# A change to a kernel

A Trainium2 kernel in Tile. Each change is traced through the code before it is run; then its result is given, and at the end why.

## The inputs

From the reference program:

~~~python
kernel_name = 'mk_gnn_ffn_d2_gnn_r16_b8f389'
~~~

The reference program's inputs, by name, type and shape:

~~~text
x: float32 [3125, 256]
src: int32 [100000]
dst: int32 [100000]
edge_weight: float32 [100000]
L0_gnn_weight: float32 [5, 256, 256]
L0_gnn_w_ih: float32 [768, 256]
L0_gnn_w_hh: float32 [768, 256]
L0_gnn_b_ih: float32 [768]
L0_gnn_b_hh: float32 [768]
L0_ffn_W1: float32 [256, 1024]
L0_ffn_b1: float32 [1024]
L0_ffn_Wg: float32 [1024, 8]
L0_ffn_bg: float32 [8]
L0_ffn_Wd: float32 [8, 1024, 256]
L0_ffn_bd: float32 [8, 256]
L1_gnn_W: float32 [8, 256, 32]
L1_gnn_a: float32 [8, 160]
L1_ffn_gate_w: float32 [256, 16]
L1_ffn_gate_b: float32 [16]
L1_ffn_w1: float32 [16, 256, 512]
L1_ffn_b1: float32 [16, 512]
L1_ffn_w2: float32 [16, 512, 256]
L1_ffn_b2: float32 [16, 256]
L1_ffn_gamma: float32 [256]
L1_ffn_beta: float32 [256]
~~~

## The kernel

This version passes the check below. Parts that the changes do not touch are left out, as marked.

~~~python
from contextlib import ExitStack
import concourse.bass as bass
import concourse.tile as tile
from concourse import mybir
from concourse._compat import with_exitstack
F32 = mybir.dt.float32
F32R = mybir.dt.float32r
BF = mybir.dt.bfloat16
I32 = mybir.dt.int32
AF = mybir.ActivationFunctionType
ALU = mybir.AluOpType
AX = mybir.AxisListType
# ... lines 13 to 15 left out
P = 128
# ... lines 17 to 19 left out
NT = 25
NP = NT * P
# ... lines 22 to 24 left out
NCS = 832
# ... lines 26 to 38 left out
HID = 1024
# ... lines 40 to 46 left out
NI = 2 * NT
NS = MT1 * 2
EX = GEXP
def split(nc, hi, lo, v):
    nc.scalar.copy(hi, v)
    nc.vector.tensor_tensor(lo, v, hi.bitcast(F32), ALU.subtract)
# ... lines 53 to 79 left out
def tables(keep,tc,dram,src_c,dst_c,w_c,src_r,tab,rec,ident,loads,first,also):
# ... lines 81 to 92 left out
    before=cp.tile([P,P],F32,name="before")
    nc.vector.tensor_scalar(before,ti,0.0,None,op0=ALU.is_gt)
# ... lines 95 to 111 left out
    with tc.tile_pool(name="tp0",bufs=1) as tp:
# ... lines 113 to 147 left out
    wk=st.enter_context(tc.tile_pool(name="twk",bufs=2))
    pa=st.enter_context(tc.tile_pool(name="tpa",bufs=2,space=PSUM))
    ended=[]
    def adjacency():
        mk0=wk.tile([P,2],F32,name="mk0",bufs=1); nc.vector.memset(mk0,0.0)
# ... lines 153 to 158 left out
        def sums(k,same,nxt):
            b=k//8
            if k%8==0: B[b,"s"]=pa.tile([P,16,3],F32,name="sums")
            for i in range(2):
                ops=[(same[j][:,(2+i)*P:(3+i)*P],2*k+j) for j in range(i,2)]
                if nxt: ops+=[(nxt[j][:,i*P:(i+1)*P],2*k+2+j) for j in range(2)]
                for n,(l,c) in enumerate(ops):
                    nc.tensor.matmul(B[b,"s"][:,k%8*2+i],l,w3[:,c],start=(n==0),stop=(n==len(ops)-1))
        def scatter(b):
            nonlocal turn
            vals=wk.tile([P,16],F32,name="vals",bufs=NBT)
            nc.vector.tensor_reduce(vals,B.pop((b,"s")),AX.X,ALU.add)
            mk=B.pop((b,"m"))
            tt=wk.tile([P,16],F32,name="tt")
            v=lambda x: x.rearrange("p (w a) -> p w a",a=4)
            nc.vector.scalar_tensor_tensor(v(tt),v(mk),0.0,spare[:,None,:].to_broadcast([P,4,4]),op0=ALU.is_equal,op1=ALU.mult)
            idx=wk.tile([P,16],I32,name="idx",bufs=NBT)
# ... lines 176 to 190 left out
        for k in range(NC//2):
            if k%8==0: B[k//8,"m"]=wk.tile([P,16],F32,name="mk",bufs=3)
            mk=B[k//8,"m"][:,k%8*2:k%8*2+2]
            cnt=wk.tile([P,2],F32,name="cnt")
            same=[]
            for i in range(2):
                c=2*k+i; n=(3+i)*P
                t=wk.tile([P,n],BF,name=f"same{i}",bufs=3)
# ... lines 199 to 215 left out
    def onehots(pool,c0,n,na,hi):
        lo=pool.tile([P,n,P],BF,name="lo")
        if na:
# ... lines 219 to 221 left out
            nc.scalar.activation(lo[:,0:na],d,AF.Relu,bias=1.0,scale=-1.0)
        if na<n:
            nc.vector.tensor_tensor(lo[:,na:],niob[:,None,:].to_broadcast([P,n-na,P]),nlo[:,c0+na:c0+n,None].to_broadcast([P,n-na,P]),ALU.is_equal)
        if hi is not None:
            nc.vector.tensor_tensor(hi,iob[:,None,0:NT].to_broadcast([P,16,NT]),hib[:,c0:c0+16,None].to_broadcast([P,16,NT]),ALU.is_equal)
        return lo
    tot=pn.tile([P,NT],F32,name="num")
    base=cp.tile([P,NT],F32,name="base")
    def counts(first):
        with tc.tile_pool(name="tcn",bufs=3) as cn:
            ops=[]
            for c0 in range(0,NC,8):
                yield
                if c0%16==0: hi=cn.tile([P,16,NT],BF,name="hi")
                lo=onehots(cn,c0,8,5,None if c0%16 else hi)
                yield
                for a in ops: nc.tensor.matmul(*a[:3],start=(a[3]==0),stop=(a[3]==NC-1))
                ops=[(tot,lo[:,i],hi[:,c0%16+i],c0+i) for i in range(8)]
                next(first,None)
                yield
            for a in ops: nc.tensor.matmul(*a[:3],start=(a[3]==0),stop=(a[3]==NC-1))
            yield
    def bases():
        with tc.tile_pool(name="tb",bufs=1) as tb:
# ... lines 246 to 261 left out
    slot=cp.tile([P,NC],F32,name="slot")
    cnt2=cp.tile([P,NC],F32,name="cnt2")
    f=lambda t: t.rearrange("p n c -> p (n c)")
    def ranks(rk,p1,also):
        def lows(lo,c0,a,b):
            nc.vector.tensor_tensor(lo[:,a:b],niob[:,None,:].to_broadcast([P,b-a,P]),nlo[:,c0+a:c0+b,None].to_broadcast([P,b-a,P]),ALU.is_equal)
        def begin(b):
            c0=b*16
            lo=rk.tile([P,16,P],BF,name="lo"); hi=rk.tile([P,16,NT],BF,name="hi",bufs=3)
            d=rk.tile([P,RA,P],BF,name="d")
            for i in range(RA): nc.scalar.activation(d[:,i],iob,AF.Abs,bias=nlo[:,c0+i:c0+i+1])
            nc.scalar.activation(lo[:,0:RA],d,AF.Relu,bias=1.0,scale=-1.0)
            lows(lo,c0,RA,RA+3)
            yield
            nc.vector.tensor_tensor(hi,iob[:,None,0:NT].to_broadcast([P,16,NT]),hib[:,c0:c0+16,None].to_broadcast([P,16,NT]),ALU.is_equal)
            yield
            lows(lo,c0,RA+3,RA+6)
            yield
            lows(lo,c0,RA+6,16)
            yield
            num=pn.tile([P,16,NT],F32,name="num")
            for i in range(16): nc.tensor.matmul(num[:,i],lo[:,i],hi[:,i],start=True,stop=True)
            nc.scalar.copy(cnc[:,:,1:17].rearrange("p n c -> p c n"),num)
            nxt.append((lo,hi))
# ... lines 286 to 301 left out
        def finish(b,g,ct,hi):
            c0=b*16
            gm=rk.tile([P,16,NT],F32,name="gm",bufs=1)
            nc.vector.tensor_tensor(gm,g,hi,ALU.mult)
# ... lines 306 to 316 left out
        for b in range(NBT):
            c0=b*16
            lo,hi=nxt.pop(0)
# ... lines 320 to 323 left out
            def rank(q):
# ... lines 325 to 331 left out
                for i in range(4): nc.tensor.transpose(tp[:,i],lo[:,q*4+i],identb)
# ... lines 333 to 369 left out
            last=finish(b,g,ct,hi)
# ... lines 371 to 377 left out
    with tc.manual_schedule(engines={mybir.EngineType.PE,mybir.EngineType.DVE}):
        next(pairs,None)
        with gpr, tc.tile_pool(name="gprp",bufs=2,space=PSUM) as prp:
# ... lines 381 to 384 left out
        with tc.tile_pool(name="gno",bufs=2) as pre, tc.tile_pool(name="rwk",bufs=2) as rk, tc.tile_pool(name="tps",bufs=1,space=PSUM) as p1:
# ... lines 386 to 405 left out
class Gated:
# ... lines 407 to 462 left out
    def run(self,tab,order,x1,xn1):
# ... lines 464 to 492 left out
        def make_gates(l,c0,wd,pa):
# ... lines 494 to 504 left out
            def prod(o,ih,hh):
                ps=pp.tile([P,512],F32,name="pg",bufs=3)
                ops=[]
                for on,w,v in ((hh,whh,S["hh"]),(ih,V,S["ag"])):
                    if on: ops+=[(w[a],v[b],k) for k in range(KF) for a,b in ((0,0),(0,1),(1,0))]
                for n,(w,v,k) in enumerate(ops):
                    nc.tensor.matmul(ps[:,0:wd],w[:,k,o*P:(o+1)*P],v[:,k,0:wd],start=(n==0),stop=(n==len(ops)-1))
# ... lines 512 to 568 left out
        live=[]
# ... lines 570 to 580 left out
                    at=ga.tile([P,TB,512],F32R,name="at",bufs=3)[:,0:nb,0:wd]
# ... lines 582 to 614 left out
        self.before=pool.tile([P,P],BF,name=f"be{name}")
        nc.vector.tensor_scalar(self.before,ti,0.0,None,op0=ALU.is_gt)
# ... lines 617 to 630 left out
        at=fw.tile([P,8,E],F32,name="at")[:,0:n]
# ... lines 632 to 693 left out
def ffn0(tc,xn,W1,b1,Wg,bg,Wd,bd,yt,pall,ident,down,dram,beside):
# ... lines 695 to 697 left out
    hd=dram.tile([NP,HID],F32,name="hd")
    xn3=xn.rearrange("(t p) d -> p t d",p=P)
    hd3=hd.rearrange("(t p) d -> p t d",p=P)
    Wdh=fp.tile([P,GEXP,KH,D],F32R,name="Wdh"); Wdl=fp.tile([P,GEXP,KH,D],F32R,name="Wdl")
    with tc.tile_pool(name="f1c",bufs=1,reuse_waits="tile") as fc:
# ... lines 703 to 708 left out
      with tc.tile_pool(name="f1",bufs=2,reuse_waits="tile") as fw, tc.tile_pool(name="f1p",bufs=2,space=PSUM,reuse_waits="tile") as pp:
# ... lines 710 to 808 left out
    with tc.tile_pool(name="f2a",bufs=1,reuse_waits="tile") as fa, tc.tile_pool(name="f2ap",bufs=1,space=PSUM,reuse_waits="tile") as pp:
# ... lines 810 to 815 left out
    with tc.tile_pool(name="f2",bufs=2,reuse_waits="tile") as fw, tc.tile_pool(name="f2p",bufs=2,space=PSUM,reuse_waits="tile") as pp:
        aside=beside()
        def rows(m):
            hr=fw.tile([P,HID],F32,name="hr",bufs=4)
            nc.gpsimd.indirect_dma_start(out=hr,out_offset=None,in_=hd[:,:],in_offset=bass.IndirectOffsetOnAxis(ap=idg[:,m:m+1],axis=0))
# ... lines 821 to 831 left out
            py=pp.tile([P,D],F32,name="py")
# ... lines 833 to 847 left out
class Nodes:
# ... lines 849 to 852 left out
    def setup(self):
        tc,nc=self.tc,self.tc.nc
        with tc.tile_pool(name="np0",bufs=1,reuse_waits="tile") as pool:
# ... lines 856 to 875 left out
    def run(self,x1,yt,ysc,pall,x2,tab_d,hs_hi,hs_lo,ident):
# ... lines 877 to 879 left out
        with tc.tile_pool(name="n1",bufs=2,reuse_waits="tile") as fw, tc.tile_pool(name="n1p",bufs=3,space=PSUM,reuse_waits="tile") as pp:
# ... lines 881 to 931 left out
BC = 16
NB = NCS // BC
GB = BC // 2
RD = ()
HY = (1, 3)
class Edges:
    def __init__(self,tc,pool,dram,g1_a):
# ... lines 939 to 953 left out
        self.c0r=cp.tile([1,NB],F32,name="c0r")
# ... lines 955 to 971 left out
    def setup(self,keep,rec,recw,ident):
# ... lines 973 to 976 left out
        rsl=dram.tile([NB,P,P],F32,name="rsl")
        esl=dram.tile([NB,P,P],F32,name="esl")
        cfl=dram.tile([NCS],F32,name="cfl")
        cbl=dram.tile([NCS],F32,name="cbl")
        ohl=dram.tile([NB,2,P],F32,name="ohl")
        self.til,self.lol,self.rsl,self.esl,self.cfl,self.cbl,self.ohl=til,lol,rsl,esl,cfl,cbl,ohl
        with tc.tile_pool(name="ep",bufs=1,reuse_waits="tile") as ep, tc.tile_pool(name="epp",bufs=2,space=PSUM,reuse_waits="tile") as epp:
            rc=ep.tile([P,NCS],I32,name="rc")
            q=nc.sync.dma_start(rc,rec.rearrange("(p c) t -> p (c t)",p=P))
            for j in recw: tc.add_manual_dep(q.ins,j.name,SYNC(),reason="the edges by source")
            yield
            srf=ep.tile([P,NCS],F32,name="srf")
            self.dsti=keep.tile([P,NCS],I32,name="dsti"); self.lof=keep.tile([P,NCS],F32,name="lof")
            nc.vector.tensor_single_scalar(self.dsti,rc,(1<<SH)-1,op=ALU.bitwise_and)
            lof=self.lof
            self.sources(rc,srf,lof)
            edge=ep.tile([1,P],F32,name="edge_"); nc.vector.memset(edge,-5.0)
            nc.sync.dma_start(lin[None,0:P],edge)
            nc.sync.dma_start(lin[None,NSL+P:NSL+2*P],edge)
            for dst,srct,off in ((lin,srf,P),(lol,lof,0)):
                for b in range(0,NCS,P):
                    n=min(P,NCS-b)
                    ps=epp.tile([P,P],F32,name="tp0")
                    nc.tensor.transpose(ps[0:n,:],srct[:,b:b+n],ident)
                    rw=ep.tile([P,P],BF if dst is lol else F32,name="rwl" if dst is lol else "rw",bufs=3)
                    nc.scalar.copy(rw[0:n,:],ps[0:n,:])
                    nc.sync.dma_start(dst[off+b*P:off+(b+n)*P].rearrange("(a b) -> a b",b=P),rw[0:n,:])
                    yield
        with tc.tile_pool(name="eq",bufs=1,reuse_waits="tile") as ep:
            Q=104; S8=NCS//Q
            cur=ep.tile([Q,S8,P],F32,name="cur")
            nc.sync.dma_start(cur,lin[P:P+NSL].rearrange("(q s p) -> q s p",s=S8,p=P))
            for shift,lt,ct in ((-1,rsl,cfl),(1,esl,cbl)):
                oth=ep.tile([Q,S8,P],F32,name="oth")
                nc.sync.dma_start(oth,lin[P+shift:P+shift+NSL].rearrange("(q s p) -> q s p",s=S8,p=P))
                f=oth
                nc.vector.tensor_tensor(f,cur,oth,ALU.not_equal)
                nc.vector.tensor_scalar_mul(f,f,-BIG)
                lv=lt.rearrange("b (j q h) p -> j q b h p",j=4,q=4)
                for s8 in range(S8):
                    for hf in range(2):
                        nc.sync.dma_start(lv[s8%4,hf*2+s8//4],f[hf::2,s8,None,:].to_broadcast([NB,HEADS,P]))
                    yield
                m=ep.tile([Q,S8],F32,name="m_",bufs=2)
                nc.vector.tensor_reduce(m,f,AX.X,ALU.min)
                nc.sync.dma_start(ct.rearrange("(q s) -> q s",s=S8),m)
            lastb=ep.tile([NB,1],BF,name="lastb"); lastc=ep.tile([NB,1],F32,name="lastc")
            nc.sync.dma_start(lastb,lol.rearrange("(b s) -> b s",b=NB)[:,BC*P-1:BC*P])
            nc.vector.tensor_copy(lastc,lastb)
            oh2=ep.tile([NB,2,P],F32,name="oh2")
            nc.vector.tensor_scalar(oh2[:,0],iota_r[0:NB],lastc,None,op0=ALU.is_equal)
            nc.vector.tensor_scalar(oh2[:,1],iota_r[0:NB],lastc,None,op0=ALU.not_equal)
            nc.sync.dma_start(ohl[:,:,:],oh2)
            nc.sync.dma_start(c0r,rsl[:,0,0:1].rearrange("b s -> s b"))
            nc.vector.tensor_scalar(c0r,c0r,0.0,None,op0=ALU.is_equal)
            tf=ep.tile([1,NG],F32,name="tf")
            nc.sync.dma_start(tf,lin[P:P+NSL].rearrange("(g s) -> g s",s=2*P)[:,0:1].rearrange("g s -> s g"))
            nc.vector.tensor_scalar_min(tf,tf,float(NP-1))
            tid=ep.tile([1,NG],I32,name='tid'); nc.vector.tensor_copy(tid,tf)
            nc.vector.tensor_single_scalar(tid,tid,7,op=ALU.logical_shift_right)
            nc.sync.dma_start(til[:,:],tid)
    def sources(self,rc,srf,lof):
        nc=self.tc.nc
        nc.vector.tensor_single_scalar(rc,rc,SH,op=ALU.logical_shift_right)
        nc.vector.tensor_copy(srf,rc)
        nc.vector.tensor_single_scalar(rc,rc,127,op=ALU.bitwise_and)
        nc.vector.tensor_copy(lof,rc)
        neg=rc.bitcast(F32)
        nc.vector.tensor_scalar(neg,srf,float(NP),-1000.0,op0=ALU.is_ge,op1=ALU.mult)
        nc.vector.tensor_add(lof,lof,neg)
    def run(self,rec,tab_d,hs_hi,hs_lo,acc,ident):
        tc,nc,iota_p,iota_r,ones,wa,c0r=self.tc,self.tc.nc,self.iota_p,self.iota_r,self.ones,self.wa,self.c0r
        til,lol,rsl,esl,cfl,cbl,ohl=self.til,self.lol,self.rsl,self.esl,self.cfl,self.cbl,self.ohl
        st=ExitStack()
        cp=st.enter_context(tc.tile_pool(name="ec",bufs=1,reuse_waits="tile"))
        dsti,lof=self.dsti,self.lof
        hdp=st.enter_context(tc.tile_pool(name="hdp",bufs=11,reuse_waits="tile"))
        wk=st.enter_context(tc.tile_pool(name="wk",bufs=2,reuse_waits="tile"))
        ps_h=st.enter_context(tc.tile_pool(name="ps_h",bufs=2,space=PSUM,reuse_waits="tile"))
        ps_t=st.enter_context(tc.tile_pool(name="ps_t",bufs=1,space=PSUM,reuse_waits="tile"))
        ps_a=st.enter_context(tc.tile_pool(name="ps_a",bufs=1,space=PSUM,reuse_waits="tile"))
# ... lines 1058 to 1063 stand in the diff
        perm=lambda ap: ap.rearrange("o (j q h) -> o h q j",j=4,q=4)
        hqj=lambda ap: ap.rearrange("o h (q j) -> o h q j",q=4)
        def loads(k):
            b=blk[k]={"hd":[],"lt":[],"ohT":[],"oh":[],"ab":{},"df":{},"v":{}}
            for nm,l in (("rs",rsl),("es",esl)):
                t=wk.tile([P,P],F32,name=nm,bufs=3)
                nc.sync.dma_start(t,l[k])
                b[nm]=t
            b["cf"]=wk.tile([1,HEADS,17],F32,name="cf",bufs=3)
            b["cb"]=wk.tile([1,HEADS,17],F32,name="cb",bufs=3)
            nc.vector.memset(b["cf"][:,:,0],-BIG)
            nc.vector.memset(b["cb"][:,:,16],-BIG)
            nc.sync.dma_start(b["cf"][:,:,1:17],cfl[None,None,k*BC:(k+1)*BC].to_broadcast([1,HEADS,BC]))
            nc.sync.dma_start(b["cb"][:,:,0:16],cbl[None,None,k*BC:(k+1)*BC].to_broadcast([1,HEADS,BC]))
            b["tid"]=wk.tile([1,GB],I32,name="tid_",bufs=4)
            nc.sync.dma_start(b["tid"],til[:,k*GB:(k+1)*GB])
            if k:
                b["oh1"]=wk.tile([1,2,P],F32,name="oh1",bufs=3)
                nc.sync.dma_start(b["oh1"],ohl[k-1:k])
            b["l32"]=wk.tile([P,4,4,HEADS],F32,name="l32")
        def gathers(k,s):
            b=blk[k]
            t=hdp.tile([P,QC,R],F32,name="hd")
            for c in range(QC):
                nc.gpsimd.indirect_dma_start(out=t[:,c],out_offset=None,in_=tab_d[:,:],
                    in_offset=bass.IndirectOffsetOnAxis(ap=dsti[:,k*BC+s*QC+c:k*BC+s*QC+c+1],axis=0))
            b["hd"].append(t)
            lt=wk.tile([P,QC*P],BF,name="loT",bufs=4)
            nc.sync.dma_start(lt,lol[None,(k*BC+s*QC)*P:(k*BC+(s+1)*QC)*P].to_broadcast([P,QC*P]))
            b["lt"].append(lt)
        def rows(k,s):
            b=blk[k]
            o=wk.tile([P,QC*P],F32R,name="ohT",bufs=4)
            lt=b["lt"][s]
            if s in RD:
                nc.vector.tensor_scalar(o,lt,iota_p[:,0:1],None,op0=ALU.is_equal)
            else:
                nc.scalar.activation(lt,lt,AF.Abs,bias=self.niota_p)
                nc.scalar.activation(o,lt,AF.Relu,bias=1.0,scale=-1.0)
            b["ohT"].append(o)
        def a_id(k,g):
            blk[k]["v"][g]=nc.tensor.value_load(blk[k]["tid"][0:1,g:g+1],min_val=0,max_val=NT-1)
        def a_hs(k,g):
            b=blk[k]; s,gl=divmod(g,2)
            v=b["v"].pop(g)
            hp=ps_h.tile([P,2,512],F32,name="hp")
            for c in range(2):
                l=b["ohT"][s][:,(gl*2+c)*P:(gl*2+c+1)*P]
                nc.tensor.matmul(hp[:,c,0:R],l,hs_hi[:,bass.ds(v,1)].rearrange("p a r -> p (a r)"),start=True,stop=False)
                nc.tensor.matmul(hp[:,c,0:R],l,hs_lo[:,bass.ds(v,1)].rearrange("p a r -> p (a r)"),start=False,stop=True)
            b["hp",g]=hp
        def a_df(k,g):
            b=blk[k]; s,gl=divmod(g,2); hp=b.pop(("hp",g))
            df=b["df"][g]=wk.tile([P,2,R],F32,name="df",bufs=3)
            nc.vector.tensor_tensor(df,b["hd"][s][:,gl*2:gl*2+2],hp[:,:,0:R],ALU.subtract)
        def a_t(k,g):
            b=blk[k]; df=b["df"].pop(g); s,gl=divmod(g,2)
            dT=ps_t.tile([P,2,2,P],F32,name="dT")
            for c in range(2):
                for half in range(2):
                    nc.tensor.transpose(dT[:,half,c],df[:,c,half*P:(half+1)*P],ident)
            ab=b["ab"][g]=wk.tile([P,2,2,2,P],F32,name="ab",bufs=3)
            nc.scalar.activation(ab[:,0],dT,AF.Abs)
            nc.scalar.activation(ab[:,1],dT,AF.Square)
            nc.scalar.copy(b["l32"][:,gl*2:gl*2+2,s],df[:,:,D:R])
        def a_red(k,q):
            b=blk[k]
            if q==0: b["al"]=ps_a.tile([P,P],F32,name="al")
            al=b["al"]
            for kind in range(2):
                for half in range(2):
                    for j in range(4):
                        ab=b["ab"][q*2+j//2]
                        nc.tensor.matmul(al[32*j:32*j+32,:],wa[:,kind,half,q],ab[:,kind,half,j%2],
                            start=(q==0 and kind==0 and half==0),stop=False,tile_position=(0,32*j),skip_group_check=True)
        def maxima(k):
            b=blk[k]; al=b["al"]
            rv=lambda t: t.rearrange("o h c -> o (h c)")[:,::-1]
            fl=lambda t: t.rearrange("o h c -> o (h c)")
            for j in range(4):
                nc.tensor.matmul(al[32*j:32*j+32,:],b["l32"][:,j].rearrange("p q h -> p (q h)"),ident,start=False,stop=True,
                    tile_position=(0,32*j),skip_group_check=True)
            yield
            t=wk.tile([P,P],F32,name="t02")
            nc.scalar.activation(t,al,AF.Copy,scale=0.2)
            yield
            alpha=wk.tile([P,P],F32,name="alpha")
            nc.vector.tensor_tensor(alpha,t,al,ALU.max)
            mf=wk.tile([P,P],F32,name="mf")
            nc.vector.tensor_tensor_scan(mf,b["rs"],alpha,-BIG,op0=ALU.add,op1=ALU.max)
            yield
            m=ps_m.tile([P,512],F32,name="pm")
            nc.tensor.matmul(m[0:1,0:P],mf[:,P-1:P],ident,start=True,stop=True)
            yield
            d1=wk.tile([1,HEADS,17],F32,name="d1")
            nc.scalar.copy(hqj(d1[:,:,1:17]),perm(m[0:1,0:P]))
            nc.scalar.copy(d1[:,:,0],(blk[k-1]["S"] if k else carry0)[:,:,16])
            yield
            S=b["S"]=wk.tile([1,HEADS,17],F32,name="S",bufs=3)
            nc.vector.tensor_tensor_scan(fl(S),fl(b["cf"]),fl(d1),-BIG,op0=ALU.add,op1=ALU.max)
            yield
            r=wk.tile([1,P],F32,name="rowm")
            nc.scalar.copy(perm(r),hqj(S[:,:,0:16]))
            yield
            nc.tensor.matmul(m[:,128:129],r,ones[:,0:1],start=True,stop=True)
            yield
            mf2=wk.tile([P,P],F32,name="mf2")
            nc.vector.tensor_tensor_scan(mf2,b["rs"],alpha,m[:,128:129],op0=ALU.add,op1=ALU.max)
            mb=wk.tile([P,P],F32,name="mb")
            nc.vector.tensor_tensor_scan(mb[:,::-1],b["es"][:,::-1],mf2[:,::-1],-BIG,op0=ALU.add,op1=ALU.max)
            yield
            nc.tensor.matmul(m[0:1,256:256+P],mb[:,0:1],ident,start=True,stop=True)
            yield
            d2=wk.tile([1,HEADS,17],F32,name="d2")
            nc.gpsimd.memset(d2[:,:,16],-BIG)
            nc.scalar.copy(hqj(d2[:,:,0:16]),perm(m[0:1,256:256+P]))
            yield
            U=wk.tile([1,HEADS,17],F32,name="U")
            nc.vector.tensor_tensor_scan(rv(U),rv(b["cb"]),rv(d2),-BIG,op0=ALU.add,op1=ALU.max)
            if k:
                fr=wk.tile([1,HEADS],F32,name="fr")
                nc.vector.tensor_sub(fr,S[:,:,0],U[:,:,0])
            yield
            r=wk.tile([1,P],F32,name="rowm")
            nc.scalar.copy(perm(r),hqj(U[:,:,1:17]))
            if k: nc.scalar.activation(fr,fr,AF.Exp,scale=c0r[:,k:k+1])
            yield
            nc.tensor.matmul(m[:,129:130],r,ones[:,0:1],start=True,stop=True)
            yield
            mm=wk.tile([P,P],F32,name="mm")
            nc.vector.tensor_tensor_scan(mm[:,::-1],b["es"][:,::-1],mf2[:,::-1],m[:,129:130],op0=ALU.add,op1=ALU.max)
            nc.vector.tensor_sub(mm,alpha,mm)
            yield
            ew=wk.tile([P,P],F32,name="ew")
            nc.scalar.activation(ew,mm,AF.Exp)
            yield
            if k:
                nc.tensor.matmul(m[:,136:144],b["oh1"][:,0],fr,start=True,stop=False)
                nc.tensor.matmul(m[:,136:144],b["oh1"][:,1],ones,start=False,stop=True)
            nc.tensor.transpose(m[:,384:512],ew,ident)
            yield
            for q in range(4):
                nc.scalar.copy(b["hd"][q][:,:,D:R],m[:,384:512].rearrange("p (j q h) -> p q j h",j=4,q=4)[:,q])
            if k:
                b["sc"]=wk.tile([P,HEADS],F32,name="sc")
                nc.scalar.copy(b["sc"],m[:,136:144])
            yield
        def c_id(k,g):
            blk[k]["u",g]=nc.vector.value_load(blk[k]["tid"][0:1,g:g+1],min_val=0,max_val=NT-1)
        def c_start(k):
            if k:
                u=blk[k-1]["u",GB-1]
                a=acc[:,bass.ds(u,1),0:D].rearrange("p a (h o) -> p (a h) o",o=HD)
                nc.vector.tensor_tensor(a,a,blk[k]["sc"][:,:,None].to_broadcast([P,HEADS,HD]),ALU.mult)
                a=acc[:,bass.ds(u,1),D:R].rearrange("p a h -> p (a h)")
# ... lines 1219 to 1247 stand in the diff
            b=blk[k]; u=b["u",g]
            a=acc[:,bass.ds(u,1)].rearrange("p a r -> p (a r)")
            nc.vector.tensor_tensor(a,a,b["ag"],ALU.add)
        LAG=2*GB
        def at(f,t,n=GB):
            if 0<=t<NB*n: f(*divmod(t,n))
        with tc.manual_schedule(engines={mybir.EngineType.PE,mybir.EngineType.DVE,mybir.EngineType.Activation}):
            part=iter(())
            for t in range(NB*GB+LAG+1):
                k,g=divmod(t,GB); q=t//2
                if t==0:
                    loads(0); loads(1)
                    for i in range(2): at(gathers,i,4)
                    rows(0,0); rows(0,1); a_id(0,0); a_id(0,1); a_hs(0,0)
                elif g==0 and k+1<NB: loads(k+1)
                if t%2==0: at(gathers,q+2,4)
                c=t-LAG
                next(part,None)
                at(c_id,c)
                at(a_df,t)
                at(c_add,c-1)
                if c>=0 and g==0 and c<NB*GB: c_start(c//GB)
                next(part,None)
                if c%2==0: at(c_hi,c//2,4)
                at(a_t,t-1)
                if t%2 and t>=3: at(a_red,q-1,4)
                at(a_id,t+2)
                at(a_hs,t+1)
                at(c_mm,c)
                if g==1 and 0<k<=NB: part=maxima(k-1)
                next(part,None)
                if t%2: at(rows,q+2,4)
                if c%2: at(c_w,c//2+1,4)
                else:
                    at(c_oh,c//2+1,4); at(c_lo,c//2,4)
        st.close()
def ffn1(ctx,tc,x3,xn,y0,gw,gb,w1,b1,w2,b2,gamma,beta,out,ident,down,dram):
    nc=tc.nc
    st=ExitStack()
    fp=st.enter_context(tc.tile_pool(name="qp",bufs=1,reuse_waits="tile"))
    xnd=dram.tile([NP,D],F32,name="xnd"); xnd3=xnd.rearrange("(t p) d -> p t d",p=P)
    yt=dram.tile([2*NP+MT1*TS,D],F32,name="yt1"); yt3=yt[0:2*NP,:].rearrange("(k t p) d -> p k t d",p=P,k=2)
    gam=fp.tile([P,D],F32,name="gam"); bet=fp.tile([P,D],F32,name="bet")
    nc.scalar.dma_start(gam,gamma[None,:].to_broadcast([P,D])); nc.scalar.dma_start(bet,beta[None,:].to_broadcast([P,D]))
    gs=fp.tile([P,2,NT],F32,name="gs")
    b1s=fp.tile([P,MT1,KM],F32,name="b1s")
    idg=fp.tile([P,NS],I32,name="idg1"); idy=fp.tile([P,NS],I32,name="idy1")
    eid=fp.tile([P,MT1],I32,name="eid1")
    for t0 in range(0,NT,5): nc.scalar.dma_start(xnd3[:,t0:t0+5],xn[:,t0:t0+5])
    fc=st.enter_context(tc.tile_pool(name="qc",bufs=1,reuse_waits="tile"))
    with tc.tile_pool(name="qw",bufs=2,reuse_waits="tile") as fw:
        gwt=fc.tile([P,KF,32],F32,name="gwt"); nc.vector.memset(gwt,0.0); nc.scalar.dma_start(gwt[:,:,0:MEXP],gw.rearrange("(k p) f -> p k f",p=P))
        gbb=fc.tile([P,MEXP],F32,name="gbb"); nc.scalar.dma_start(gbb,gb[None,:].to_broadcast([P,MEXP]))
        b2t=fc.tile([MEXP,D],F32,name="b2t"); nc.scalar.dma_start(b2t,b2)
        b1r=fc.tile([MEXP,MF],F32,name="b1r"); nc.scalar.dma_start(b1r,b1)
        ti=fc.tile([P,P],I32,name="ti1"); nc.gpsimd.iota(ti,pattern=[[1,P]],base=0,channel_multiplier=-1)
        before=fc.tile([P,P],BF,name="be1"); nc.vector.tensor_scalar(before,ti,0.0,None,op0=ALU.is_gt)
        ones=fc.tile([P,P],BF,name="on1"); nc.vector.memset(ones,1.0)
        ri=fc.tile([P,P],I32,name="ri1"); nc.gpsimd.iota(ri,pattern=[[1,P]],base=0,channel_multiplier=0)
        iof=fc.tile([P,P],F32,name="iof"); nc.vector.tensor_copy(iof,ri)
        pi=fc.tile([P,NI],I32,name="pi1"); nc.gpsimd.iota(pi,pattern=[[P,NI]],base=1,channel_multiplier=1)
        ipi=fc.tile([P,1],I32,name="ipi"); nc.gpsimd.iota(ipi,pattern=[[0,1]],base=0,channel_multiplier=1)
        iop=fc.tile([P,1],F32,name="iop"); nc.vector.tensor_copy(iop,ipi)
        pick=fc.tile([P,NI],F32,name="pick"); nc.vector.tensor_copy(pick,pi)
        si=fw.tile([P,NS],I32,name="si1",bufs=1); nc.gpsimd.iota(si,pattern=[[P,NS]],base=2*NP+1,channel_multiplier=1)
        spare=fw.tile([P,NS],F32,name="spare1",bufs=1); nc.vector.tensor_copy(spare,si)
        with tc.tile_pool(name="qp1",bufs=2,space=PSUM,reuse_waits="tile") as pp:
            bc=[P,NT,MEXP]
            lg=fw.tile(bc,F32,name="lg",bufs=1)
            for runs in ([(0,4),(4,4),(8,4),(12,4)],[(16,3),(19,3),(22,3)]):
                n0=runs[0][1]; R=32*len(runs)
                pl=pp.tile([P,4*P],F32,name="pl",bufs=1)
                xTs=[]
                for t0,n in runs:
                    xT=fw.tile([P,KF,4*P],F32,name="xT",bufs=4)
                    for k in range(KF):
                        ps=pp.tile([P,4*P],F32,name="tp")
                        for i in range(n): nc.tensor.transpose(ps[:,i*P:(i+1)*P],xn[:,t0+i,k*P:(k+1)*P],ident)
                        if k: nc.vector.tensor_copy(xT[:,k,0:n*P],ps[:,0:n*P])
                        else: nc.scalar.copy(xT[:,k,0:n*P],ps[:,0:n*P])
# ... lines 1328 to 1373 left out
            hi=fw.tile([P,NI],F32,name="hi",bufs=1); lo=fw.tile([P,NI],F32,name="lo1",bufs=1)
            nc.vector.tensor_copy(hi,hi_i); nc.vector.tensor_copy(lo,sli)
            pid=pp.tile([P,NS],F32,name="pl",bufs=1)
            for c0 in range(0,NI,10):
                ol=fw.tile([P,10,P],F32,name="ol"); orr=fw.tile([P,10,NS],F32,name="orr")
                nc.vector.tensor_tensor(ol,iof[:,None,:].to_broadcast([P,10,P]),lo[:,c0:c0+10,None].to_broadcast([P,10,P]),ALU.is_equal)
                nc.vector.tensor_tensor(orr,iof[:,None,0:NS].to_broadcast([P,10,NS]),hi[:,c0:c0+10,None].to_broadcast([P,10,NS]),ALU.is_equal)
# ... lines 1381 to 1402 left out
    with tc.tile_pool(name="q2",bufs=2,reuse_waits="tile") as fw, tc.tile_pool(name="q2p",bufs=2,space=PSUM,reuse_waits="tile") as pp:
# ... lines 1404 to 1451 left out
            py=pp.tile([P,2,D],F32,name="py")
# ... lines 1453 to 1468 left out
    with tc.tile_pool(name="q3",bufs=2,reuse_waits="tile") as fw:
# ... lines 1470 to 1503 left out
):
    nc=tc.nc
    ctx.enter_context(nc.allow_non_contiguous_dma(reason="weights by feature tile"))
    dram=ctx.enter_context(tc.tile_pool(name="dram",bufs=1,space=DRAM))
# ... lines 1508 to 1537 left out
    with tc.tile_pool(name="hs_",bufs=1,reuse_waits="tile") as hp:
# ... lines 1539 to 1545 left out
    with tc.tile_pool(name="x3w",bufs=2,reuse_waits="tile") as fw:
# ... lines 1547 to 1601 left out
~~~

## The check

Each version is built for the chip and then run in the instruction-level simulator with its race detector on. The run must end, and the outputs must be finite and agree with the reference within bounds. A version can fail by a data race, a semaphore race, a deadlock, NaN or inf, wrong values, a read of memory that it has not written, or a refusal by the build. The simulator fills memory that was never written with NaN and refuses most reads of bytes that still belong to an earlier tile. Tile gives a tile its slot at its first write; tiles of one tag take their slots in the order in which the code first writes them, while other ready work may be reordered; a deadlock over slots is found when the kernel is built.

## Change 1, to the kernel above

~~~diff
--- before.py
+++ after.py
@@ -1058,6 +1058,7 @@
         ps_g=st.enter_context(tc.tile_pool(name="ps_g",bufs=1,space=PSUM,reuse_waits="tile"))
         ps_m=st.enter_context(tc.tile_pool(name="ps_m",bufs=1,space=PSUM,reuse_waits="tile"))
         QC=4
+        two=lambda k,s: s in HY and k<NB-2
         nc.gpsimd.memset(acc,0.0)
         carry0=cp.tile([1,HEADS,17],F32,name="carry0"); nc.vector.memset(carry0,-BIG)
         blk={}
@@ -1219,29 +1220,29 @@
                 nc.vector.tensor_tensor(a,a,blk[k]["sc"],ALU.mult)
         def c_oh(k,s):
             c0=k*BC+s*QC
-            o=[wk.tile([P,2,P],ty,name=f"ohs{i}",bufs=1) for i,ty in ((0,F32),(1,F32R))] if s in HY else [wk.tile([P,QC,P],F32,name="ohs",bufs=1)]
+            o=[wk.tile([P,2,P],ty,name=f"ohs{i}",bufs=1) for i,ty in ((0,F32),(1,F32R))] if two(k,s) else [wk.tile([P,QC,P],F32,name="ohs",bufs=1)]
             n=QC//len(o)
             for i,t in enumerate(o):
                 nc.vector.tensor_tensor(t,iota_r[:,None,:].to_broadcast([P,n,P]),lof[:,c0+n*i:c0+n*i+n,None].to_broadcast([P,n,P]),ALU.is_equal)
-            if s not in HY: o=[o[0][:,0:2],o[0][:,2:4]]
+            if len(o)==1: o=[o[0][:,0:2],o[0][:,2:4]]
             blk[k]["oh"].append(o)
         def c_w(k,s):
             h=blk[k]["hd"][s]
             f=h[:,:,0:D].rearrange("p c (h o) -> p c h o",o=HD)
             nc.vector.tensor_tensor(f,f,h[:,:,D:R,None].to_broadcast([P,QC,HEADS,HD]),ALU.mult)
         def c_hi(k,s):
-            if s not in HY: return
+            if not two(k,s): return
             b=blk[k]
             b["hi"]=wk.tile([P,2,R],F32R,name="whi"); b["lo"]=wk.tile([P,2,R],F32R,name="wlo",bufs=1)
             nc.scalar.copy(b["hi"],b["hd"][s][:,2:4])
         def c_lo(k,s):
-            if s not in HY: return
+            if not two(k,s): return
             b=blk[k]
             nc.vector.tensor_tensor(b["lo"],b["hd"][s][:,2:4],b["hi"].bitcast(F32),ALU.subtract)
         def c_mm(k,g):
             b=blk[k]; s,gl=divmod(g,2)
             ag=b["ag"]=ps_g.tile([P,R],F32,name="ag")
-            ops=[(c,v) for c in range(2) for v in ((b["hi"][:,c],b["lo"][:,c]) if gl and s in HY else (b["hd"][s][:,2*gl+c],))]
+            ops=[(c,v) for c in range(2) for v in ((b["hi"][:,c],b["lo"][:,c]) if gl and two(k,s) else (b["hd"][s][:,2*gl+c],))]
             for n,(c,v) in enumerate(ops):
                 nc.tensor.matmul(ag,b["oh"][s][gl][:,c],v,start=(n==0),stop=(n==len(ops)-1))
         def c_add(k,g):
~~~

### Trace

1. Hunks in order.
 - Hunk 1 adds `two=lambda k,s: s in HY and k<NB-2`. With NCS=832 and BC=16, NB=52, so `two` is false for k=50 and k=51.
 - `c_oh`: the choice of tags `ohs0`/`ohs1` (F32 and F32R, [P,2,P] each) or `ohs` (F32, [P,4,P]) now goes by `two(k,s)`. All have bufs=1 in `wk`.
 - `c_oh`: the split test becomes `len(o)==1`.
 - `c_hi`, `c_lo`: early return by `two`; tags `whi` (2 bufs) and `wlo` (1).
 - `c_mm`: the operand list goes by `two`; bank `ps_g` "ag".

2. Is `two` in scope with the right arguments? It is defined in `run` before the nested functions, and NB and HY are module names. `at(f,t,n)` calls `f(*divmod(t,n))`, so `c_oh`, `c_hi` and `c_lo` receive (k,s) with n=4. `c_mm` computes `s,gl=divmod(g,2)` before using `two(k,s)`. No printed later line in `run` rebinds `two`. Closed.

3. Do the four sites agree for each (k,s)? At k=49, s=1: `two` is true, `c_oh` makes two tiles, `c_hi` and `c_lo` write `hi`/`lo`, and `c_mm` with gl=1 reads them. At k=50, s=1: `c_oh` makes one [P,4,P] tile, n=4//1=4, with `lof[:,c0:c0+4]`, then slices it 0:2 and 2:4; `c_hi` and `c_lo` return; `c_mm` reads `b["hd"][s][:,2*gl+c]`, for gl=1 columns 2 and 3. The one-hot for gl=1 column c is o[:,2+c], chunk c0+2+c. These match. No stale `b["hi"]` is read.

4. Are the matmul dtypes legal? For k=50, lhs `ohs` is F32 and rhs `hd` is F32, the pair already used by s=0 and s=2. For k<50 the gl=1 pair is F32R with F32R. No mixed pair appears. Numerically, full F32 replaces a hi/lo split, which is at least as precise. Closed.

5. Slot order on `ohs` (bufs=1). Previously its users alternated s=0, s=2, with s=1 and s=3 on `ohs0`/`ohs1`. Now in blocks 50 and 51 each of s=0..3 uses `ohs` consecutively. When is each written relative to the last read of its predecessor? In the loop, with c=t-LAG, the order is `at(c_mm,c)` and then, for even c, `at(c_oh,c//2+1,4)`. Index j=c//2 is the quarter.
 Take c=402 (k=50, g=2; quarter 201, s=1). `c_mm(50,2)` reads gl=0 of quarter 201, then `c_oh` for quarter 202 is issued. At c=403, `c_mm(50,3)` reads gl=1 of quarter 201.
 So `c_oh(50,2)` first-writes its `ohs` tile before, in code order, `c_mm(50,3)` reads `ohs` of quarter 201.

6. Does that mean a deadlock? The scheduling is `tc.manual_schedule(engines={PE, DVE, Activation})`, which fixes those engines' queues in program order. The DVE `tensor_tensor` of `c_oh(50,2)` must wait for release of quarter 201's slot, and that release depends on the last accessor, the PE matmul of `c_mm(50,3)` at c=403.
 What does this matmul wait on? It writes `ag`, `ps_g` bufs=1, tag "ag". The previous `ag` (g=2) must be read by `c_add(50,2)`, called as `at(c_add,c-1)` at c=403, on DVE after `c_oh(50,2)` at c=402. DVE at `c_oh` waits on PE `c_mm(50,3)`; PE waits on DVE `c_add(50,2)`, queued behind `c_oh`. That is a cycle.

7. Was the passing code free of it? There, quarter 201 had `ohs0`/`ohs1` and quarter 202 had `ohs`, whose last reader was quarter 200 (c=400, 401), already issued by c=402. For s=1 after s=3 of the same alternation the margin is likewise two quarters. So the alternation was what gave the one-buffer tags their double buffering.

8. Which collision is met first? Quarter 200 (k=50,s=0) takes `ohs` at c=398, after quarter 198, whose readers are c=396 and 397: fine. Quarter 201 takes `ohs` at c=400, in iteration t=416, right after `c_mm(50,0)`. Quarter 200 still has `c_mm(50,1)` at c=401 to come. So the cycle already closes at c=400: the write of `ohs` for quarter 201 needs `c_mm(50,1)`, which needs `ag` released by `c_add(50,0)` at c=401, behind it on DVE.
 The new tile's first write precedes in code the old tile's last read.

9. Could reordering or early release save it? DVE and PE are named in `manual_schedule`, so their order stands. Could the tile be released at its last access before the new first write? The release depends on all accessors, `c_mm(50,1)` included. Nothing in the printed code frees the slot sooner.

10. Remaining places. `whi`/`wlo` only lose users. The shape of `ohs` is unchanged, so no space grows. The last block's `c_oh` stops through `0<=t<NB*n`. No other fault.

11. Forecast: the values and operands agree, but the single `ohs` slot is taken by consecutive quarters while the earlier one-hot still has a later matmul, and DVE and PE wait on each other from c=400. The build finds this slot cycle: a deadlock on every schedule.

Verdict before the run: it deadlocks (chance of passing: 4 in 100).

### Result

The version deadlocked.

~~~text
DeadlockException: Deadlock detected!
Tile ohs_67547 (needed by I-67548, InstTensorTensor from kernel.py::1226) is waiting for a slot of tag 'ohs' (without tag= or offset=, a tile's tag is its name) of pool 'wk' (bufs=1); all of that tag's slots are held by ohs_67468.
Tile ag_67575 (needed by I-67576, InstMatmult from kernel.py::1247) is waiting for a slot of tag 'ag' (without tag= or offset=, a tile's tag is its name) of pool 'ps_g' (bufs=1); all of that tag's slots are held by ag_67544.
If the tiles on a line above must be live at the same time, raise bufs= for their tag or give some of them another tag.
  line 1599, in kernel: with tile.TileContext(nc) as tc:
~~~

## Trying a fix

Step 8 found it: ohs_67547 (line 1226) waits on ohs_67468, and ag_67575 (line 1247) on ag_67544. Each bufs=1. The odd quarters need storage apart from `ohs`; their idle `ohs0` and `ohs1` supply it without space, with `ohs1` read as F32.

~~~diff
--- before.py
+++ after.py
@@ -1221,9 +1221,10 @@
         def c_oh(k,s):
             c0=k*BC+s*QC
-            o=[wk.tile([P,2,P],ty,name=f"ohs{i}",bufs=1) for i,ty in ((0,F32),(1,F32R))] if two(k,s) else [wk.tile([P,QC,P],F32,name="ohs",bufs=1)]
+            o=[wk.tile([P,2,P],ty,name=f"ohs{i}",bufs=1) for i,ty in ((0,F32),(1,F32R))] if s in HY else [wk.tile([P,QC,P],F32,name="ohs",bufs=1)]
             n=QC//len(o)
             for i,t in enumerate(o):
                 nc.vector.tensor_tensor(t,iota_r[:,None,:].to_broadcast([P,n,P]),lof[:,c0+n*i:c0+n*i+n,None].to_broadcast([P,n,P]),ALU.is_equal)
             if len(o)==1: o=[o[0][:,0:2],o[0][:,2:4]]
+            elif not two(k,s): o[1]=o[1].bitcast(F32)
             blk[k]["oh"].append(o)
         def c_w(k,s):
~~~

Consecutive quarters alternate between `ohs` and the pair `ohs0`/`ohs1` again, so each first write follows the last read of its slot. No tile grows. Blocks 50 and 51 still skip the split. Ones and zeros survive F32R, and the bitcast keeps both matmul operands F32. The later read of `hd` in odd quarters ends before slot reuse, as 11 buffers already allow for even ones. The remaining risk is the build's view of the bitcast weights. Chance of passing: 91 in 100.

The patched version passed the check.

The pass confirms that odd quarters of blocks 50 and 51 can use `ohs0` and `ohs1` without the slot cycle; the patched version was not run on a chip. The patch cures the fault. It gives up the single [P,4,P] one-hot in those quarters and keeps the rest, including the skipped split. No run tested the bitcast alone, so its need is not proven. The code shows no other place to mend.

## Why change 1 failed

With a single slot under a tag, a new tile's first write waits for the old tile's last reader, so in fixed queue order that reader may not depend on work queued behind the write. The rule comes from the release by all accessors and `manual_schedule`, which lists PE and DVE. Before the change, each tag's previous user was two quarters back, with its matmuls already earlier in program order.

On a chip. The build stops while the instructions are being ordered, so no program exists and nothing reaches a chip.

The trace in hindsight. Steps 5, 6 and 8 decided it: `ohs` for the next quarter is requested before the last matmul on the old one, and `ag` with `c_add` closes the loop.

Step 8's "c=398, after quarter 198, whose readers are c=396 and 397: fine" holds, because quarter 199 is s=3 of block 49 and uses `ohs0`/`ohs1`.

The result settles step 9's doubt: neither reordering nor early release frees the slot. The pass of the patched version agrees with step 7: restoring the alternation of tags, here together with the bitcast, was enough.

To carry over. When a change sends more consecutive tiles to a `bufs=1` tag, find the old tile's last reader in the fixed program order. If it comes after the new tile's first write, follow what it waits for: neither it nor any of that work may be queued behind that write on its engine.
